# A change to a kernel

A Trainium2 kernel in raw Bass. Each change is traced through the code before it is run; then its result is given, and at the end why.

## The inputs

From the reference program:

~~~python
kernel_name = 'mk_gnn_resnorm_d4_gnn_r64_1f97db'
~~~

The reference program's inputs, by name, type and shape:

~~~text
x: float32 [100000, 96]
src: int32 [50000]
dst: int32 [50000]
edge_weight1: float32 [50000, 1]
L1_gnn_W: float32 [96, 96]
L1_gnn_b: float32 [96]
L1_gnn_prelu_a: float32 [1]
L2_gnn_w2: float32 [2, 96, 96]
L2_gnn_b2: float32 [96]
L2_gnn_w3: float32 [3, 96, 96]
L2_gnn_b3: float32 [96]
L2_gnn_w4: float32 [4, 96, 96]
L2_gnn_b4: float32 [96]
L2_gnn_attn_w: float32 [288, 3]
L2_gnn_attn_b: float32 [3]
L2_gnn_fus_w: float32 [288, 96]
L2_gnn_fus_b: float32 [96]
L2_gnn_bn_gamma: float32 [96]
L2_gnn_bn_beta: float32 [96]
L3_gnn_W_l0: float32 [1, 96]
L3_gnn_b_l0: float32 [96]
L3_gnn_W_l1: float32 [96, 96]
L3_gnn_b_l1: float32 [96]
L3_gnn_W00: float32 [96, 96]
L3_gnn_b00: float32 [96]
L3_gnn_W01: float32 [96, 96]
L3_gnn_b01: float32 [96]
L3_gnn_W10: float32 [96, 96]
L3_gnn_b10: float32 [96]
L3_gnn_W11: float32 [96, 96]
L3_gnn_b11: float32 [96]
~~~

## The kernel

This version passes the check below. Parts that the changes do not touch are left out, as marked.

~~~python
from contextlib import ExitStack
import concourse.bass as bass
from concourse import mybir
P = 128
C = 96
WIDE = C + 4
MIX = 3 * C + 4
GROUP = 14
QUADS = ((0, 4), (4, 4), (8, 4), (12, 2))
EDGE, RAW, WORK, AHEAD = 7, 8, 4, 5
PARTS = ((0, 4), (4, 3))
STEPS = EDGE + 1
LINES = 2
# ... lines 14 to 16 left out
LN_EPS = 1e-5
# ... lines 18 to 25 left out
    def __init__(self, eng, sem):
        self.eng, self.sem, self.count, self.per = eng, sem, 0, None
    def step(self, ins):
        ins.then_inc(self.sem, 1)
        self.count = self.count + 1
    def wait(self):
        self.eng.wait_ge(self.sem, self.count)
def loop(eng, n, body, order=None):
# ... lines 34 to 45 left out
def spread(ap, n):
    return ap.unsqueeze(2).to_broadcast([P, ap.shape[1], n])
class Phase:
    def __init__(self, nc, name, sems):
        self.nc, self.name, self.names = nc, name, sems
    def __enter__(self):
        self.stack = ExitStack()
        self.sems = {s: self.nc.alloc_semaphore(f"{self.name}_{s}") for s in self.names}
        return self
    def sbuf(self, name, shape, dtype=F32):
        return self.stack.enter_context(self.nc.sbuf_tensor(f"{self.name}_{name}", shape, dtype))
    def psum(self, name, shape, dtype=F32):
        return self.stack.enter_context(self.nc.psum_tensor(f"{self.name}_{name}", shape, dtype))
# ... lines 59 to 66 left out
    def __init__(self, nc, name):
        self.sem, self.base = nc.alloc_semaphore(name), 0
def constants(nc, k):
    with Phase(nc, "const", ["made", "loaded"]) as ph:
        made, loaded = ph.sems["made"], ph.sems["loaded"]
        block = ph.block()
# ... lines 73 to 89 left out
def sort_edges(nc, k, name, fields, table, fills=None, maps=None):
    L, E, W = k.L, k.E, len(fields)
    inner, outer = L.bit_length() - 1, (P * L).bit_length() - 1
    full, rem = E // L, E % L
    sems = ["filled", "loaded", "own", "shown", "turned", "copied", "sorted", "stored"]
# ... lines 95 to 110 left out
        block = ph.block()
# ... lines 112 to 133 left out
            def _(pool):
                if fills:
                    fills.pool(ph, pool)
                if maps:
                    maps.pool(ph, pool)
# ... lines 139 to 219 left out
        def _(act):
            for n in range(turns):
                into = along if n % 2 else across
                act.wait_ge(s["turned"], n + 1)
                for w in range(1, W):
                    ins = nc.scalar.activation(into[:, w, :], turned[w][:, 0:L], ACT.Copy)
                ins.then_inc(s["copied"], 1)
class MapScatter:
    SEMS = ["map_made"]
    def __init__(self, nc, k, side, nodes):
        self.nc, self.k, self.side = nc, k, side
        self.node_map = nodes.rearrange("n (m two) -> (n m) two", two=2)
    def buffers(self, ph):
        self.entry = ph.sbuf("entry", [P, self.k.T, 2])
# ... lines 234 to 246 left out
class Side:
    def __init__(self, name, stack, nc, T):
        def sb(what, shape, dtype=F32):
            return stack.enter_context(nc.sbuf_tensor(f"{name}_{what}", shape, dtype))
# ... lines 251 to 270 left out
        after = ph.sbuf("after", [P, 1])
        ends = ph.sbuf("ends", [P, T])
        counts = ph.sbuf("counts", [P, T])
        ones = ph.sbuf("ones", [P, T])
# ... lines 275 to 278 left out
        spare = ph.sbuf("spare", [P, 3])
        spread_key = ph.psum("spread_key", [P, P])
        carried = ph.psum("carried", [P, 1])
        rows = [table[w, 0:k.EP].rearrange("(p t) -> p t", p=P) for w in range(2 if weight is None else 3)]
        n_loaded = 16 * (len(rows) + 1)
        block = ph.block()
# ... lines 285 to 354 left out
        def _(pe):
            pe.wait_ge(s["shown"], 1)
            nc.tensor.transpose(spread_key[:, :], side.key[:, 0:1].to_broadcast([P, P]), k.ident[:, :])\
              .then_inc(s["spread"], 1)
            pe.wait_ge(s["counted"], 1)
            nc.tensor.matmul(carried[:, :], side.carries[:, :], counts[:, T - 1:T], start=True, stop=True)\
              .then_inc(s["carried"], 1)
# ... lines 362 to 364 left out
        block = ph.block()
        @block.gpsimd
        def _(pool):
            maps.pool(ph, pool)
def edge_pass(nc, k, name, side, finish, table, index, weight=None, added=None, scale=None, fix_scale=None,
              meets=None, jobs=()):
    batches = k.T // EDGE
    sets = 1 if jobs else 2
    lag = 2 if jobs else 0
    sems = ["own", "joined", "weighed", "chained", "copied", "tail", "carried", "fixed", "met", "rooted", "inverted"]
# ... lines 375 to 380 left out
        rows = ph.sbuf("rows", [P, WORK, EDGE, C])
# ... lines 382 to 398 left out
        ph.edge = dict(side=side, sums=sums, total=total, scale=scale, batches=batches, sets=sets,
                       tail=tail, fix=fix, carried=carried, fix_scale=fix_scale)
# ... lines 401 to 403 left out
        block = ph.block()
# ... lines 405 to 572 left out
    batches = k.T // EDGE
    sems = ["spread", "kept", "weighed", "bridged", "chained", "scaled", "copied", "carried", "fixed", "met", "rooted",
            "inverted"] + finish.SEMS
# ... lines 576 to 585 left out
        rows = [ph.psum(f"rows{n}", [P, 1024])[:, 0:C * EDGE] for n in range(LINES)]
# ... lines 587 to 590 left out
        ph.edge = dict(side=side, sums=sums, fix=fix, batches=batches)
# ... lines 592 to 594 left out
        block = ph.block()
# ... lines 596 to 665 left out
                nc.vector.tensor_copy(weights, weight[:, :]).then_inc(s["spread"], 1)
            nc.vector.tensor_copy(scales, scale[:, :]).then_inc(s["spread"], 1)
# ... lines 668 to 698 left out
                nc.vector.tensor_copy(weight[:, :], weights).then_inc(s["spread"], 1)
# ... lines 700 to 743 left out
class Rows:
    GROUP, DEPTH, LEAD = 8, 4, 2
    signals = ()
    normed, scaled_by_act, eps_value = False, False, LN_EPS
    width, lag, tail = C, 1, 1
    also = None
    def __init__(self, nc, k, tag, dense, batches, inputs, out, scatter=None):
        self.nc, self.k, self.tag, self.dense = nc, k, tag, dense
        self.first, self.count = batches[0], batches[1] - batches[0]
# ... lines 753 to 760 left out
    def sem(self, ph, name):
        return ph.sems[f"{self.tag}_{name}"]
    def sb(self, ph, name, shape):
        return ph.sbuf(f"{self.tag}_{name}", shape)
# ... lines 765 to 769 left out
    def row_buffers(self, ph):
        self.tiles = {name: self.sb(ph, name, [P, self.DEPTH, self.GROUP, table.shape[1]]) for name, table in self.inputs}
        self.wide_rows = self.sb(ph, "rows", [P, self.DEPTH, self.GROUP, self.width])
        self.rows = self.wide_rows[:, :, :, 0:C]
        if self.normed:
            self.square = self.sb(ph, "square", [P, 2, self.GROUP, C])
# ... lines 776 to 784 left out
    def landed(self, ph, eng, i):
        eng.wait_ge(self.sem(ph, f"loaded{i % self.DEPTH}"), (i // self.DEPTH + 1) * 16 * len(self.inputs))
    def made(self, ph, eng, i):
        eng.wait_ge(self.sem(ph, "ready"), i + 1)
    def what(self, i):
        return self.wide_rows[:, i % self.DEPTH, :, :]
    def store(self, ph, sp, i):
        if self.out is None:
            return
        rows, stored = self.what(i), self.sem(ph, f"stored{i % self.DEPTH}")
        self.made(ph, sp, i)
        start = (self.first + i) * self.GROUP * P
        if self.dense and start + self.GROUP * P > self.out.shape[0]:
            left = max(self.out.shape[0] - start, 0)
# ... lines 799 to 809 left out
    def pieces(self, i):
# ... lines 811 to 813 left out
        left = max(self.out.shape[0] - start, 0)
        return (left >= self.GROUP) + (left % self.GROUP > 0)
    def left(self, ph, eng, i):
        m = i % self.DEPTH
        if self.out is not None:
            eng.wait_ge(self.sem(ph, f"stored{m}"), 16 * sum(self.pieces(j) for j in range(m, i + 1, self.DEPTH)))
        if self.scatter is not None:
            scattered = self.k.scattered[m]
            eng.wait_ge(scattered.sem, scattered.base + 16 * self.GROUP * (i // self.DEPTH + 1))
# ... lines 823 to 866 left out
    def norm_setup(self, ph, dve):
        self.own = Order(dve, self.sem(ph, "own"))
        if self.normed:
            self.nc.vector.memset(self.eps[:, :], self.eps_value).then_inc(self.sem(ph, "spare"), 1)
    def vector_norm(self, ph, dve, q):
        if not self.normed:
            return
        if q % 2 == 0:
            self.centre(ph, dve, q // 2 - 1)
            self.scale(ph, dve, q // 2 - 2)
        else:
            self.vary(ph, dve, q // 2 - 1)
    def filled(self, ph, eng, i):
        eng.wait_ge(self.sem(ph, "filled"), i + 1)
# ... lines 881 to 894 left out
                .then_inc(self.sem(ph, "varied"), 1)
# ... lines 896 to 898 left out
            dve.wait_ge(self.sem(ph, "rooted"), i + 1)
            if i >= 2:
                dve.wait_ge(self.sem(ph, "ready"), i - 1)
# ... lines 902 to 906 left out
                  .then_inc(self.sem(ph, "ready"), 1)
# ... lines 908 to 918 left out
            ins.then_inc(self.sem(ph, "ready"), 1)
# ... lines 920 to 923 left out
                    act.wait_ge(self.sem(ph, "varied"), i - 1)
# ... lines 925 to 927 left out
                act.wait_ge(self.sem(ph, "varied"), i + 1)
                if i >= 2:
                    act.wait_ge(self.sem(ph, "ready"), i - 1)
                nc.scalar.activation(self.root[:, i % 2, :], self.spread[:, i % 2, :], ACT.Sqrt,
                                     bias=self.eps[:, 0:1], scale=1.0 / C).then_inc(self.sem(ph, "rooted"), 1)
    def vector_setup(self, ph, dve): pass
    def vector(self, ph, dve, q): pass
    def vector_end(self, ph, dve): pass
    def scalar_setup(self, ph, act): pass
    def scalar(self, ph, act, q): pass
    def tensor_setup(self, ph, pe): pass
    def tensor(self, ph, pe, q): pass
class Linear(Rows):
    signals = ("summed", "turned", "copied", "product", "taken")
    def __init__(self, nc, k, tag, dense, batches, x, out, sums=None, skip=None, scatter=None, banks=2, turned_by_act=False):
        self.sums, self.skip, self.banks, self.turned_by_act = sums, skip, banks, turned_by_act
        inputs = [("x", x)] + [(n, t) for n, t in (("sums", sums), ("skip", skip)) if t is not None]
        super().__init__(nc, k, tag, dense, batches, inputs, out, scatter)
# ... lines 946 to 951 left out
        self.product = [ph.psum(f"{self.tag}_product{n}", [P, 512])[:, 0:4 * C].rearrange("p (n c) -> p n c", c=C)
                        for n in range(self.banks)]
    def freed(self, ph, sp, i):
        sp.wait_ge(self.sem(ph, "turned"), 2 * i + 2)
        if self.sums is not None:
            sp.wait_ge(self.sem(ph, "summed"), i + 1)
        if self.skip is not None:
            sp.wait_ge(self.sem(ph, "taken"), 2 * i + 2)
    def copy(self, ph, eng, q, act):
# ... lines 961 to 965 left out
        into, what = self.turned_rows[0:C, q % 2, :, :], self.turned[q % self.banks][:, :, :]
# ... lines 967 to 992 left out
            pe.wait_ge(self.sem(ph, "taken"), q - self.banks + 1)
# ... lines 994 to 996 left out
        ins.then_inc(self.sem(ph, "product"), 1)
class GineRows(Linear):
    signals = Linear.signals + ("hidden", "activated")
    after_turn = "hidden"
    def __init__(self, nc, k, tag, dense, batches, x, sources, out, sums=None, skip=None, scatter=None, banks=2,
                 turned_by_act=False, also=None):
        self.normed, self.sources, self.also = skip is not None, sources, also
        super().__init__(nc, k, tag, dense, batches, x, out, sums, skip, scatter, banks, turned_by_act)
    def buffers(self, ph):
        self.linear_buffers(ph)
        self.w0, self.c0 = self.sb(ph, "w0", [C, C]), self.sb(ph, "c0", [C, 1])
        self.w1 = self.sb(ph, "w1", [C + 1, C])
        self.hidden_rows = self.sb(ph, "hidden_rows", [C + 1, 2, 4, P])
        self.hidden = [ph.psum(f"{self.tag}_hidden{n}", [C, 4, P]) for n in range(self.banks)]
# ... lines 1011 to 1018 left out
    def vector_setup(self, ph, dve):
        self.norm_setup(ph, dve)
        self.nc.vector.memset(self.hidden_rows[C:C + 1, :, :, :], 1.0).then_inc(self.sem(ph, "spare"), 1)
        self.add(ph, dve, 0)
    def vector(self, ph, dve, q):
# ... lines 1024 to 1028 left out
        if 0 <= q < 2 * self.count:
# ... lines 1030 to 1032 left out
            into, what = self.rows[:, m, g0:g0 + 4, :], self.product[q % self.banks][:, :, :]
            dve.wait_ge(self.sem(ph, "product"), q + 1)
            if self.skip is None:
                nc.vector.tensor_scalar(into, what, 0.0, None, ALU.max).then_inc(self.sem(ph, "taken"), 1)
# ... lines 1037 to 1039 left out
                  .then_inc(self.sem(ph, "taken"), 1)
            if q % 2:
                dve.wait_ge(self.sem(ph, "taken"), q + 1)
                dve.sem_inc(self.sem(ph, "filled" if self.normed else "ready"), 1)
        self.vector_norm(ph, dve, q)
    def scalar_setup(self, ph, act):
        act.wait_ge(self.sem(ph, "setup"), 64)
        act.wait_ge(self.sem(ph, "spare"), 1 + self.normed)
# ... lines 1048 to 1054 left out
                act.wait_ge(self.sem(ph, "product"), s - 1)
# ... lines 1056 to 1060 left out
        pe.wait_ge(self.sem(ph, "spare"), 1 + self.normed)
# ... lines 1062 to 1074 left out
class GcnRows(Linear):
    normed, width, after_turn = True, WIDE, "product"
    def __init__(self, nc, k, tag, dense, batches, x, W, b, slope, out, sums=None, scatter=None, turned_by_act=False):
        self.W, self.b, self.slope = W, b, slope
        super().__init__(nc, k, tag, dense, batches, x, out, sums, None, scatter, 2, turned_by_act)
    def buffers(self, ph):
        self.linear_buffers(ph)
        self.w, self.a = self.sb(ph, "w", [C + 1, C]), self.sb(ph, "a", [P, 1])
        self.low = self.sb(ph, "low", [P, 2, 4, C])
        if self.sums is not None:
            self.scaled = self.sb(ph, "scaled", [P, self.GROUP, C])
            self.factor = self.sb(ph, "factor", [P, self.GROUP])
# ... lines 1087 to 1091 left out
    def freed(self, ph, sp, i):
        super().freed(ph, sp, i)
        sp.wait_ge(self.sem(ph, "filled"), i + 1)
# ... lines 1095 to 1108 left out
    def vector_setup(self, ph, dve):
        self.norm_setup(ph, dve)
        self.nc.vector.memset(self.turned_rows[C:C + 1, :, :, :], 1.0).then_inc(self.sem(ph, "spare"), 1)
        dve.wait_ge(self.sem(ph, "setup"), 48)
        self.add(ph, dve, 0)
    def vector(self, ph, dve, q):
# ... lines 1115 to 1119 left out
        if 0 <= q < 2 * self.count:
# ... lines 1121 to 1123 left out
            low, what = self.low[:, q % 2, :, :], self.product[q % self.banks][:, :, :]
            dve.wait_ge(self.sem(ph, "product"), q + 1)
            if q >= 2:
                dve.wait_ge(self.sem(ph, "taken"), q - 1)
            self.own.step(nc.vector.tensor_scalar(low, what, 0.0, self.a[:, 0:1], ALU.min, ALU.mult))
            self.own.wait()
            nc.vector.scalar_tensor_tensor(self.rows[:, m, g0:g0 + 4, :], what, 0.0, low, ALU.max, ALU.add)\
              .then_inc(self.sem(ph, "taken"), 1)
            if q % 2:
                dve.wait_ge(self.sem(ph, "taken"), q + 1)
# ... lines 1134 to 1138 left out
                dve.sem_inc(self.sem(ph, "filled"), 1)
        self.vector_norm(ph, dve, q)
    def scalar_setup(self, ph, act):
        act.wait_ge(self.sem(ph, "spare"), 2)
    def scalar(self, ph, act, q):
        if self.turned_by_act:
            self.copy(ph, act, q + 2, True)
        self.scalar_norm(ph, act, q)
    def tensor_setup(self, ph, pe):
        pe.wait_ge(self.sem(ph, "setup"), 48)
        pe.wait_ge(self.sem(ph, "spare"), 2)
# ... lines 1150 to 1154 left out
class ChebRows(Rows):
    SLOTS = 2
    def __init__(self, nc, k, tag, dense, batches, sources, out, part_in=None, part_out=False, gram=None, turns=1,
                 side=None, copies=("act",)):
        self.sources = [(f"term{power}", table, power) for power, table in sources]
        self.part_in, self.part_out, self.gram, self.turns, self.copies = part_in, part_out, gram, turns, copies
        self.side = side
        self.narrow = part_in is not None
        self.signals = ("turned", "taken", "moved", "product", "scored", "exponent", "summed") + tuple(
            f"copied{j}" for j in range(len(sources)))
# ... lines 1165 to 1174 left out
    def buffers(self, ph):
        if self.part_out:
            self.tiles = {name: self.sb(ph, name, [P, self.DEPTH, self.GROUP, table.shape[1]]) for name, table in self.inputs}
            self.mixed = self.sb(ph, "mixed", [P, self.DEPTH, self.GROUP, MIX])
# ... lines 1179 to 1191 stand in the diff
        sp.wait_ge(self.sem(ph, "turned"), (2 * i + 2) * len(self.sources))
        if not self.part_out:
            sp.wait_ge(self.sem(ph, "ready"), i + 1)
    def made(self, ph, eng, i):
        if self.part_out:
# ... lines 1197 to 1199 left out
    def what(self, i):
        return self.mixed[:, i % self.DEPTH, :, :] if self.part_out else super().what(i)
    def copy(self, ph, eng, q, act):
# ... lines 1203 to 1205 left out
        for j in range(n):
            if (self.copies[j] == "act") == act:
                u = q * n + j
                eng.wait_ge(self.sem(ph, "turned"), u + 1)
                if q >= 2:
                    eng.wait_ge(self.sem(ph, "product"), (q - 1) * 4)
                into, what = self.turned_rows[0:C, q % 2, j, :, :], self.turned[u % self.turns][:, :, :]
                if act:
                    self.nc.scalar.activation(into, what, ACT.Copy).then_inc(self.sem(ph, f"copied{j}"), 1)
                else:
                    self.nc.vector.tensor_copy(into, what).then_inc(self.sem(ph, f"copied{j}"), 1)
    def vector_setup(self, ph, dve):
        self.norm_setup(ph, dve)
        self.nc.vector.memset(self.turned_rows[C:C + 1, :, :, :, :], 1.0).then_inc(self.sem(ph, "spare"), 1)
        if not self.part_out:
            self.nc.vector.memset(self.wide_rows[:, :, :, C:WIDE], 1.0).then_inc(self.sem(ph, "spare"), 1)
    def vector(self, ph, dve, q):
        self.copy(ph, dve, q + 1, False)
        i = q // 2
        if self.part_out:
            if 0 <= q < 2 * self.count:
# ... lines 1227 to 1229 left out
                for c in (1, 3):
                    dve.wait_ge(self.sem(ph, "product"), 4 * q + c + 1)
                    self.nc.vector.tensor_copy(self.mixed[:, m, q % 2 * 4 + c, :], self.product[c][:, 0:MIX])\
                        .then_inc(self.sem(ph, "moved"), 1)
            return
        if self.narrow and 0 <= q < 2 * self.count:
            self.landed(ph, dve, i)
            for c in range(4):
                into = self.mixed[:, i % self.DEPTH, q % 2 * 4 + c, :]
                dve.wait_ge(self.sem(ph, "product"), 4 * q + c + 1)
                self.nc.vector.tensor_tensor(into, into, self.product[c][:, 0:MIX], ALU.add)\
                    .then_inc(self.sem(ph, "taken"), 1)
        if q % 2 == 0:
            self.scores(ph, dve, i - 1)
        else:
            self.mix(ph, dve, i - 1)
    def scores(self, ph, dve, i):
        if 0 <= i < self.count:
            nc, m = self.nc, self.mixed_slot(i)
            self.taken_all(ph, dve, i)
            logits = self.mixed[:, m, :, 3 * C:3 * C + 3]
            if i:
                dve.wait_ge(self.sem(ph, "scored"), i)
            if i >= 2:
                dve.wait_ge(self.sem(ph, "ready"), i - 1)
# ... lines 1255 to 1260 left out
            nc.vector.tensor_tensor(self.score[:, i % 2, :, :], logits, spread(self.most[:, :], 3), ALU.subtract)\
              .then_inc(self.sem(ph, "scored"), 1)
    def taken_all(self, ph, eng, i):
        if self.part_out:
            eng.wait_ge(self.sem(ph, "taken"), 4 * i + 4)
            eng.wait_ge(self.sem(ph, "moved"), 4 * i + 4)
        else:
            eng.wait_ge(self.sem(ph, "taken"), 8 * i + 8)
    def taken_one(self, ph, eng, q, c):
        if self.part_out:
            eng.wait_ge(self.sem(ph, "moved" if c % 2 else "taken"), 2 * q + c // 2 + 1)
        else:
            eng.wait_ge(self.sem(ph, "taken"), 4 * q + c + 1)
    def mix(self, ph, dve, i):
        if 0 <= i < self.count:
            nc, own, m, r = self.nc, self.own, self.mixed_slot(i), i % self.DEPTH
            score, rows = self.score[:, i % 2, :, :], self.rows[:, r, :, :]
            at = slice((self.first + i) * self.GROUP, (self.first + i + 1) * self.GROUP)
            mask = self.mask[:, i % 2, :] if self.dense else self.side.is_end[:, at]
            dve.wait_ge(self.sem(ph, "exponent"), i + 1)
            own.step(nc.vector.tensor_reduce(self.most[:, :], score, AX_X, ALU.add))
            own.wait()
            own.step(nc.vector.reciprocal(self.most[:, :], self.most[:, :]))
            own.wait()
            own.step(nc.vector.tensor_tensor(self.most[:, :], self.most[:, :], mask, ALU.mult))
            own.wait()
            own.step(nc.vector.tensor_tensor(score, score, spread(self.most[:, :], 3), ALU.mult))
            if i >= self.DEPTH:
# ... lines 1289 to 1304 stand in the diff
            into, first = self.gram
            dve.wait_ge(self.sem(ph, "summed"), self.count)
            what = self.sum[:, 0:C + 1]
            if first:
                self.own.step(self.nc.vector.tensor_copy(into, what))
            else:
                self.own.step(self.nc.vector.tensor_tensor(into, into, what, ALU.add))
            self.own.wait()
    def scalar_setup(self, ph, act):
        act.wait_ge(self.sem(ph, "spare"), 1 if self.part_out else 2)
    def scalar(self, ph, act, q):
        nc = self.nc
        self.copy(ph, act, q + 1, True)
        if not self.narrow and 0 <= q < 2 * self.count:
            i = q // 2
            m, slots = self.mixed_slot(i), self.DEPTH if self.part_out else self.SLOTS
            if q % 2 == 0 and i >= slots:
                if self.part_out:
                    self.left(ph, act, i - slots)
                else:
                    act.wait_ge(self.sem(ph, "ready"), i - slots + 1)
            for c in ((0, 2) if self.part_out else range(4)):
                act.wait_ge(self.sem(ph, "product"), 4 * q + c + 1)
                nc.scalar.activation(self.mixed[:, m, q % 2 * 4 + c, :], self.product[c][:, 0:MIX], ACT.Copy)\
                  .then_inc(self.sem(ph, "taken"), 1)
        i = q // 2 - 1
        if not self.part_out and q % 2 == 0 and 0 <= i < self.count:
            act.wait_ge(self.sem(ph, "scored"), i + 1)
            nc.scalar.activation(self.score[:, i % 2, :, :], self.score[:, i % 2, :, :], ACT.Exp)\
              .then_inc(self.sem(ph, "exponent"), 1)
    def tensor_setup(self, ph, pe):
        pe.wait_ge(self.sem(ph, "spare"), 1 if self.part_out else 2)
    def turn(self, ph, pe, q, j):
        n = len(self.sources)
        if j < n and 0 <= q < 2 * self.count:
# ... lines 1340 to 1342 left out
            if u >= self.turns:
                before = u - self.turns
                pe.wait_ge(self.sem(ph, f"copied{before % n}"), before // n + 1)
# ... lines 1346 to 1349 left out
    def tensor(self, ph, pe, q):
        nc, n = self.nc, len(self.sources)
        valid = 0 <= q < 2 * self.count
        if valid:
            for j in range(n):
                pe.wait_ge(self.sem(ph, f"copied{j}"), q + 1)
        for c in range(4):
            self.turn(ph, pe, q + 1, c)
            if not valid:
                continue
            if q:
                self.taken_one(ph, pe, q - 1, c)
            into = self.product[c][:, 0:MIX]
            for j, (_, _, power) in enumerate(self.sources):
                rows = C + 1 if power == 0 else C
                start = self.from_column(power)
                ins = nc.tensor.matmul(into[:, start:], self.turned_rows[0:rows, q % 2, j, c, :],
                                       self.k.folded[0:rows, power, start:MIX], start=(j == 0), stop=(j == n - 1),
                                       skip_group_check=True)
            ins.then_inc(self.sem(ph, "product"), 1)
        i = q // 2 - 2
        if not self.part_out and q % 2 == 1 and 0 <= i < self.count:
            pe.wait_ge(self.sem(ph, "ready"), i + 1)
# ... lines 1373 to 1378 left out
class StartRows(Rows):
    normed, scaled_by_act, width = True, True, WIDE
    eps_value = LN_EPS / (1.0 + ALPHA / THETA) ** 2
    def __init__(self, nc, k, tag, batches, x, sums, out):
        super().__init__(nc, k, tag, True, batches, [("x", x), ("sums", sums)], out)
    def buffers(self, ph):
        self.row_buffers(ph)
    def freed(self, ph, sp, i):
        sp.wait_ge(self.sem(ph, "filled"), 2 * i + 2)
    def vector_setup(self, ph, dve):
        self.norm_setup(ph, dve)
    def vector(self, ph, dve, q):
        nc, i = self.nc, q // 2
        if q % 2 == 0 and 0 <= i < self.count:
            m = i % self.DEPTH
            if i >= self.DEPTH:
                self.left(ph, dve, i - self.DEPTH)
            self.landed(ph, dve, i)
            nc.vector.scalar_tensor_tensor(self.rows[:, m, :, :], self.tiles["sums"][:, m, :, :], 1.0 / (THETA + ALPHA),
                                           self.tiles["x"][:, m, :, 0:C], ALU.mult, ALU.add)\
              .then_inc(self.sem(ph, "filled"), 1)
            nc.vector.tensor_copy(self.wide_rows[:, m, :, C:WIDE], self.tiles["x"][:, m, :, C:WIDE])\
              .then_inc(self.sem(ph, "filled"), 1)
# ... lines 1402 to 1440 stand in the diff
        self.scalar_norm(ph, act, q)
class ChannelNormRows(Linear):
    normed, after_turn = True, "product"
    def __init__(self, nc, k, tag, dense, batches, x, mid, out, scaled_by_act):
        self.scaled_by_act = scaled_by_act
        super().__init__(nc, k, tag, dense, batches, mid, out, skip=x)
    def buffers(self, ph):
        self.linear_buffers(ph)
# ... lines 1449 to 1458 left out
    def vector_setup(self, ph, dve):
        self.norm_setup(ph, dve)
    def vector(self, ph, dve, q):
        i, m = q // 2, q // 2 % self.DEPTH
        if 0 <= q < 2 * self.count:
# ... lines 1464 to 1467 left out
            dve.wait_ge(self.sem(ph, "product"), q + 1)
            self.nc.vector.tensor_tensor(self.rows[:, m, g0:g0 + 4, :], self.product[q % self.banks][:, :, :],
                                         self.tiles["skip"][:, m, g0:g0 + 4, 0:C], ALU.add)\
                .then_inc(self.sem(ph, "taken"), 1)
            if q % 2:
                dve.wait_ge(self.sem(ph, "taken"), q + 1)
                dve.sem_inc(self.sem(ph, "centred"), 1)
        self.vector_norm(ph, dve, q)
    def scalar_setup(self, ph, act):
        act.wait_ge(self.sem(ph, "spare"), 1)
    def scalar(self, ph, act, q):
        self.copy(ph, act, q + 2, True)
        self.scalar_norm(ph, act, q)
# ... lines 1481 to 1488 left out
def own_rows(nc, k, name, table, index, out, degree, jobs):
    batches = k.T // EDGE
    sems = ["kept"] + [f"stored{h}" for h in range(RAW)]
    width = table.shape[1]
    with Phase(nc, name, sems + [n for job in jobs for n in job.SEMS]) as ph:
        s = ph.sems
        raw = ph.sbuf("raw", [P, RAW, EDGE, width])
        into = out[0:k.EP, :].rearrange("(p t) c -> p t c", p=P)
        for job in jobs:
            job.buffers(ph)
        block = ph.block()
# ... lines 1500 to 1532 left out
def run_jobs(block, ph, jobs, steps, vector_first=None):
# ... lines 1534 to 1546 left out
    def _(act):
        for job in jobs:
            job.scalar_setup(ph, act)
        for b in range(steps):
            for job in jobs:
                for q in share(job, b, steps):
                    job.scalar(ph, act, q)
    @block.tensor
    def _(pe):
        for job in jobs:
            job.tensor_setup(ph, pe)
        for b in range(steps):
            for job in jobs:
                for q in share(job, b, steps):
                    job.tensor(ph, pe, q)
def slot_rows(nc, k, name, slots, beside=()):
    jobs = (slots,) + tuple(beside)
    with Phase(nc, name, [n for job in jobs for n in job.SEMS]) as ph:
        for job in jobs:
            job.buffers(ph)
        block = ph.block()
# ... lines 1568 to 1579 left out
        def _(pool):
            slots.pool_run(ph, pool)
        run_jobs(block, ph, jobs, steps)
    slots.count_scatters()
class Finish:
    SEMS = []
    def buffers(self, ph, k): pass
# ... lines 1587 to 1590 left out
    def vector(self, ph, dve, b): pass
# ... lines 1592 to 1608 left out
class Residual:
    SEMS = [f"residual{w}" for w in range(WORK)]
    LEAD = WORK - 1
    def __init__(self, nc, k, rows):
        self.nc, self.batches = nc, k.T // EDGE
        self.rows = rows[0:k.EP, :].rearrange("(p t) c -> p t c", p=P)
    def buffers(self, ph):
        self.res = ph.sbuf("res", [P, WORK, EDGE, C])
# ... lines 1617 to 1627 left out
class Store(Finish):
# ... lines 1629 to 1631 left out
    def __init__(self, nc, k, out):
        self.nc, self.k, self.table = nc, k, out
        self.out = out[0:k.EP, :].rearrange("(p t) c -> p t c", p=P)
# ... lines 1635 to 1651 left out
class StoreHop(Store):
    SEMS = Store.SEMS + Residual.SEMS
    copies = 1
    def __init__(self, nc, k, out, residual=None):
        super().__init__(nc, k, out)
        self.residual = Residual(nc, k, residual) if residual is not None else None
    def buffers(self, ph, k):
        if self.residual:
            self.residual.buffers(ph)
# ... lines 1661 to 1667 left out
class ScatterHop(Finish):
    SEMS = Residual.SEMS
    def __init__(self, nc, k, out, residual):
        self.nc, self.k, self.out = nc, k, out
        self.residual = Residual(nc, k, residual)
    def buffers(self, ph, k):
        self.residual.buffers(ph)
        self.start = [arrivals.base for arrivals in k.scattered]
# ... lines 1676 to 1703 left out
class WidenRows:
    SLOTS = 3
    SEMS = ["wide_made", "wide_loaded0", "wide_loaded1", "wide_loaded2", "wide_stored0", "wide_stored1", "wide_stored2"]
    def __init__(self, nc, k, x, out):
        self.nc, self.k, self.x, self.out = nc, k, x, out
    def buffers(self, ph):
        self.rows = ph.sbuf("wide_rows", [P, self.SLOTS, GROUP, WIDE])
        self.last = ph.sbuf("wide_last", [P, GROUP, WIDE])
# ... lines 1712 to 1722 left out
    def issue(self, ph, sp):
        s, k, slots = ph.sems, self.k, self.SLOTS
# ... lines 1725 to 1743 left out
        before = (batches - 1) // slots * 16 + 16
# ... lines 1745 to 1749 left out
class FillRows:
    SEMS = ["fill_made", "fill_stored"]
    def __init__(self, nc, fills):
        self.nc, self.fills = nc, fills
    def buffers(self, ph):
        self.tiles = []
        for n, (table, values) in enumerate(self.fills):
            rows = table.shape[0] // P
            per = max(d for d in range(1, rows + 1) if rows % d == 0 and d * table.shape[1] <= 4096)
            self.tiles.append((ph.sbuf(f"fill{n}", [P, per, table.shape[1]]), per, rows // per, values))
# ... lines 1760 to 1808 left out
        def _(act):
            act.wait_ge(s["degrees"], 1)
            nc.scalar.activation(root[:, :], deg[:, :], ACT.Sqrt).then_inc(s["rooted"], 1)
# ... lines 1812 to 1867 left out
        def _(act):
            act.wait_ge(s["degrees"], 1)
            nc.scalar.activation(root[:, :, :], deg[:, :, :], ACT.Sqrt).then_inc(s["rooted"], 1)
class Features:
    SEMS = ["f_loaded", "f_turned", "f_relu", "f_product", "f_biased", "f_stored0", "f_stored1"]
    def __init__(self, nc, k, W0, b0, W1, b1, out, batches):
        self.nc, self.k, self.sources = nc, k, (W0, b0, W1, b1)
        self.out = out.rearrange("(p t) c -> p t c", p=P)
        self.first, self.count = batches[0], batches[1] - batches[0]
        self.steps = range(self.count * len(QUADS))
    def buffers(self, ph):
        self.w0, self.c0 = ph.sbuf("f_w0", [C, 1]), ph.sbuf("f_c0", [C, 1])
        self.w1, self.c1 = ph.sbuf("f_w1", [C, C]), ph.sbuf("f_c1", [P, C])
        self.hidden = ph.sbuf("f_hidden", [C, 2, 4, P])
        self.made = ph.sbuf("f_made", [P, 2, GROUP, C])
        self.turned = ph.psum("f_turned", [C, 4, P])
        self.product = ph.psum("f_product", [P, 4, C])
    def sync_setup(self, ph, sp):
        W0, b0, W1, b1 = self.sources
        loaded = ph.sems["f_loaded"]
# ... lines 1888 to 1903 left out
    def vector_setup(self, ph, dve):
        dve.wait_ge(ph.sems["f_loaded"], 64)
# ... lines 1906 to 1914 left out
    def scalar_setup(self, ph, act):
        act.wait_ge(ph.sems["f_loaded"], 64)
# ... lines 1917 to 1948 left out
def fold_weights(nc, k, w, b, attn_w, attn_b, fus_w, fus_b, folded):
# ... lines 1950 to 1955 left out
    with Phase(nc, "fold", ["loaded", "own", "turned", "copied", "combined", "multiplied", "folded"]) as ph:
# ... lines 1957 to 1960 left out
        left = ph.sbuf("left", [C, 3, 3, C + 1])
        extra = ph.sbuf("extra", [C + 1, MIX])
        turned = ph.psum("turned", [C, C])
        product = ph.psum("product", [C + 1, 512])
        block = ph.block()
        @block.sync
        def _(sp):
# ... lines 1968 to 1972 left out
            for i in range(3):
                sp.dma_start(right[:, i, 0:C], fus_w[i * C:(i + 1) * C, :]).then_inc(s["loaded"], 16)
                with nc.allow_non_contiguous_dma(reason="small"):
                    sp.dma_start(right[:, i, C:C + 3], attn_w[i * C:(i + 1) * C, :]).then_inc(s["loaded"], 16)
                    sp.dma_start(left[:, 0, i, C:C + 1], b[i].rearrange("(c o) -> c o", o=1)).then_inc(s["loaded"], 16)
                sp.dma_start(extra[C:C + 1, i * C:(i + 1) * C], fus_b.rearrange("(o c) -> o c", o=1))\
                  .then_inc(s["loaded"], 16)
                n += 64
            sp.dma_start(extra[C:C + 1, 3 * C:3 * C + 3], attn_b.rearrange("(o c) -> o c", o=1)).then_inc(s["loaded"], 16)
            sp.wait_ge(s["loaded"], n + 16)
        n_loaded = 16 * (len(made) + 13)
        @block.vector
        def _(dve):
# ... lines 1986 to 1989 left out
            dve.wait_ge(s["loaded"], n_loaded)
# ... lines 1991 to 1994 left out
            for j in range(4):
# ... lines 1996 to 2007 left out
                dve.sem_inc(s["combined"], 1)
# ... lines 2009 to 2014 left out
                else:
                    nc.vector.tensor_copy(folded[0:M, j, lo:MIX], product[0:M, lo:MIX]).then_inc(s["folded"], 1)
            dve.wait_ge(s["folded"], 4)
        @block.tensor
        def _(pe):
            pe.wait_ge(s["loaded"], n_loaded)
            for n in range(len(made)):
                if n:
                    pe.wait_ge(s["copied"], n)
                nc.tensor.transpose(turned[:, :], raw[:, n, :], k.ident[0:C, 0:C]).then_inc(s["turned"], 1)
# ... lines 2025 to 2041 left out
def partial_rows(k, table, tile, load):
    start = k.NP - P * GROUP
    full, rem = (k.N - start) // GROUP, (k.N - start) % GROUP
    pairs = [(tile[0:full, :, :], table[start:start + full * GROUP, :].rearrange("(p g) c -> p g c", g=GROUP))]
    if rem:
        pairs.append((tile[full:full + 1, 0:rem, :],
                      table[start + full * GROUP:k.N, :].rearrange("(p g) c -> p g c", p=1)))
    return [(a, b) if load else (b, a) for a, b in pairs]
# ... lines 2050 to 2061 stand in the diff
        def _(sp):
            with nc.allow_non_contiguous_dma(reason="one column of 96"):
                sp.dma_start(given[:, 0:1], gamma.rearrange("(c o) -> c o", o=1)).then_inc(s["loaded"], 16)
                sp.dma_start(given[:, 1:2], beta.rearrange("(c o) -> c o", o=1)).then_inc(s["loaded"], 16)
            sp.wait_ge(s["loaded"], 32)
        @block.vector
        def _(dve):
# ... lines 2069 to 2079 left out
            dve.sem_inc(s["varied"], 1)
            dve.wait_ge(s["rooted"], 1)
            dve.wait_ge(s["loaded"], 32)
            own.step(nc.vector.reciprocal(square, root))
            own.wait()
            own.step(nc.vector.tensor_tensor(square, square, given[:, 0:1], ALU.mult))
            own.wait()
            own.step(nc.vector.tensor_tensor(shift, mean, square, ALU.mult))
# ... lines 2088 to 2099 stand in the diff
            own.wait()
        @block.scalar
# ... lines 2102 to 2112 stand in the diff
        self.N, self.E = N, E
        turn = EDGE * RAW * P
        self.EP, self.NP = -(-E // turn) * turn, -(-N // pair) * pair
        self.T = self.EP // P
        self.L = 1 << (self.T - 1).bit_length()
        assert P <= self.L <= 512
        assert self.NP - P * GROUP < N and self.EP > E and N < NOWHERE and self.NP > N + P
        def sb(what, shape, dtype=F32):
            return stack.enter_context(nc.sbuf_tensor(what, shape, dtype))
# ... lines 2122 to 2136 left out
        self.s_hop = sb("s_hop", [P, self.T])
        self.s_first = sb("s_first", [P, self.T])
        self.s_second = sb("s_second", [P, self.T])
        self.s_gcn = sb("s_gcn", [P, self.T])
        self.fix_hop = sb("fix_hop", [P, 3])
# ... lines 2142 to 2148 stand in the diff
        self.affine = sb("affine", [C, 2])
        self.centring = sb("centring", [C, C])
def graph_layers(nc, out, x, src, dst, edge_weight, W, b, slope, w2, b2, w3, b3, w4, b4, attn_w, attn_b,
                 fus_w, fus_b, gamma, beta, W_l0, b_l0, W_l1, b_l1, W00, b00, W01, b01, W10, b10, W11, b11):
    with ExitStack() as stack:
# ... lines 2154 to 2157 left out
        EP, NP = k.EP, k.NP
# ... lines 2159 to 2161 left out
        x2, x2_slots, conv, conv_slots = x2_all[0:NP, :], x2_all[NP:NP + EP, :], conv_all[0:NP, :], conv_all[NP:NP + EP, :]
# ... lines 2163 to 2165 left out
        hop_sums, mid = table("hop_sums", NP, C), table("mid", NP, WIDE)
        x3_all = table("x3", NP + EP, C)
        x3, x3_slots = x3_all[0:NP, :], x3_all[NP:NP + EP, :]
        part = table("part", EP, MIX)
        x1_slots, mid_slots = (table(n, EP, WIDE) for n in ("x1_slots", "mid_slots"))
# ... lines 2171 to 2194 left out
        batches, slots = NP // (P * Rows.GROUP), (0, EP // (P * Rows.GROUP))
# ... lines 2196 to 2215 left out
        propagate("cheb2", cheb_b, cheb_a, k.i_cheb,
                  (ChebRows(nc, k, "base", True, high, [(0, x2)], mid, gram=(total, False)),))
        propagate("cheb3", cheb_c, cheb_b, k.i_cheb,
                  (ChebRows(nc, k, "put", False, slots, [(0, x2_slots)], part, part_out=True, turns=2, copies=("dve",)),))
        sources = [(1, cheb_a), (2, cheb_b), (3, cheb_c)]
        slot_rows(nc, k, "cheb_slots", ChebRows(nc, k, "ends", False, slots, sources, mid_slots, part_in=part,
                                                gram=(total, False), turns=2, side=by_dst, copies=("act", "act", "act")))
        batch_norm(nc, k, gamma, beta)
# ... lines 2224 to 2230 stand in the diff
                                                 banks=1),
                  (GineRows(nc, k, "base", True, low, conv, second, out, skip=x3, banks=1, turned_by_act=True),))
        edge_pass(nc, k, "gine2", by_dst, Store(nc, k, sums2), conv_all, k.i_near, added=feats,
                  jobs=(GineRows(nc, k, "base", True, high, conv, second, out, skip=x3, turned_by_act=True),))
        slot_rows(nc, k, "gine2_slots", GineRows(nc, k, "ends", False, slots, conv_slots, second, None, sums=sums2,
                                                 skip=x3_slots, scatter=(by_dst, out, k.N - 1)))
# ... lines 2237 to 2256 left out
~~~

## The check

Each version is built for the chip and then run in the instruction-level simulator with its race detector on. The run must end, and the outputs must be finite and agree with the reference within bounds. A version can fail by a data race, a semaphore race, a deadlock, NaN or inf, wrong values, a read of memory that it has not written, or a refusal by the build. The simulator fills memory that was never written with NaN and refuses most reads of bytes that still belong to an earlier tile.

## Change 1, to the kernel above

~~~diff
--- before.py
+++ after.py
@@ -1179,13 +1179,15 @@
         else:
             self.row_buffers(ph)
             self.mixed = self.tiles["part"] if self.narrow else self.sb(ph, "mixed", [P, self.SLOTS, self.GROUP, MIX])
-            self.score, self.most, self.mask = (self.sb(ph, "score", [P, 2, self.GROUP, 3]),
-                                                self.sb(ph, "most", [P, self.GROUP]), self.sb(ph, "mask", [P, 2, self.GROUP]))
-            self.part = self.sb(ph, "weighted", [P, 2, self.GROUP, C])
-            self.sum = ph.psum(f"{self.tag}_sum", [C, 512])
+            self.most, self.mask = self.sb(ph, "most", [P, self.GROUP]), self.sb(ph, "mask", [P, 2, self.GROUP])
+            shared = ph.psum(f"{self.tag}_sum", [P, 512])
+            self.sum = shared[0:C, 0:P]
+            self.score = shared[:, P:P + 2 * self.GROUP * 3].rearrange("p (n g s) -> p n g s", n=2, s=3)
         self.turned_rows = self.sb(ph, "turned_rows", [C + 1, 2, len(self.sources), 4, P])
         self.turned = [ph.psum(f"{self.tag}_turned{n}", [C, 4, P]) for n in range(self.turns)]
-        self.product = [ph.psum(f"{self.tag}_product{n}", [P, 512]) for n in range(4)]
+        banks = ph.psum(f"{self.tag}_product", [P, 4, 512])
+        self.product = [banks[:, n, :] for n in range(4)]
+        self.weighted = banks[:, :, MIX + 4:MIX + 4 + 2 * C].rearrange("p n (two c) -> p n two c", c=C)
     def mixed_slot(self, i):
         return i % (self.DEPTH if self.narrow or self.part_out else self.SLOTS)
     def freed(self, ph, sp, i):
@@ -1289,16 +1291,19 @@
                 self.left(ph, dve, i - self.DEPTH)
                 dve.wait_ge(self.sem(ph, "summed"), i - self.DEPTH + 1)
             own.wait()
-            def weighted(n):
-                return self.mixed[:, m, :, n * C:(n + 1) * C], spread(score[:, :, n], C)
-            own.step(nc.vector.tensor_tensor(rows, *weighted(0), ALU.mult))
-            own.step(nc.vector.tensor_tensor(self.part[:, 0, :, :], *weighted(1), ALU.mult))
-            own.step(nc.vector.tensor_tensor(self.part[:, 1, :, :], *weighted(2), ALU.mult))
-            own.wait()
-            own.step(nc.vector.tensor_tensor(rows, rows, self.part[:, 0, :, :], ALU.add))
-            own.wait()
-            own.step(nc.vector.tensor_tensor(rows, rows, self.part[:, 1, :, :], ALU.add))
-            own.wait()
+            def pairs(ap):
+                return ap.rearrange("p (n two) c -> p n two c", two=2)
+            def by_score(into, n):
+                own.step(nc.vector.tensor_tensor(
+                    into, pairs(self.mixed[:, m, :, n * C:(n + 1) * C]),
+                    score[:, :, n].rearrange("p (n two) -> p n two", two=2).unsqueeze(3).to_broadcast([P, 4, 2, C]),
+                    ALU.mult))
+            by_score(pairs(rows), 0)
+            for n in (1, 2):
+                by_score(self.weighted, n)
+                own.wait()
+                own.step(nc.vector.tensor_tensor(pairs(rows), pairs(rows), self.weighted, ALU.add))
+                own.wait()
             dve.sem_inc(self.sem(ph, "ready"), 1)
     def vector_end(self, ph, dve):
         if self.gram is not None:
@@ -1402,39 +1407,6 @@
         self.vector_norm(ph, dve, q)
     def filled(self, ph, eng, i):
         eng.wait_ge(self.sem(ph, "filled"), 2 * i + 2)
-    def scalar_setup(self, ph, act):
-        act.wait_ge(self.sem(ph, "spare"), 1)
-    def scalar(self, ph, act, q):
-        self.scalar_norm(ph, act, q)
-class NormRows(Rows):
-    signals = ("scaled", "moved")
-    normed = True
-    def __init__(self, nc, k, tag, dense, batches, x, mid, out):
-        super().__init__(nc, k, tag, dense, batches, [("x", x), ("mid", mid)], out)
-    def buffers(self, ph):
-        self.row_buffers(ph)
-        self.mid = self.tiles["mid"][:, :, :, 0:C]
-    def wide(self, n):
-        return self.k.coefficients[:, n, :].unsqueeze(1).to_broadcast([P, self.GROUP, C])
-    def freed(self, ph, sp, i):
-        sp.wait_ge(self.sem(ph, "filled"), i + 1)
-    def vector_setup(self, ph, dve):
-        self.norm_setup(ph, dve)
-    def vector(self, ph, dve, q):
-        nc, i = self.nc, q // 2
-        if q % 2 == 0 and 0 <= i < self.count:
-            m = i % self.DEPTH
-            mid, rows = self.mid[:, m, :, :], self.rows[:, m, :, :]
-            self.landed(ph, dve, i)
-            nc.vector.tensor_tensor(mid, mid, self.wide(0), ALU.mult).then_inc(self.sem(ph, "scaled"), 1)
-            dve.wait_ge(self.sem(ph, "scaled"), i + 1)
-            nc.vector.tensor_tensor(mid, mid, self.wide(1), ALU.add).then_inc(self.sem(ph, "moved"), 1)
-            if i >= self.DEPTH:
-                self.left(ph, dve, i - self.DEPTH)
-            dve.wait_ge(self.sem(ph, "moved"), i + 1)
-            nc.vector.scalar_tensor_tensor(rows, mid, 0.0, self.tiles["x"][:, m, :, 0:C], ALU.max, ALU.add)\
-              .then_inc(self.sem(ph, "filled"), 1)
-        self.vector_norm(ph, dve, q)
     def scalar_setup(self, ph, act):
         act.wait_ge(self.sem(ph, "spare"), 1)
     def scalar(self, ph, act, q):
@@ -2050,12 +2022,11 @@
 def row_of(vector):
     return vector.rearrange("(o c) -> o c", o=1).to_broadcast([P, vector.shape[0]])
 def batch_norm(nc, k, gamma, beta):
-    with Phase(nc, "batch", ["loaded", "own", "rooted", "varied", "ready", "wide"]) as ph:
+    with Phase(nc, "batch", ["loaded", "own", "rooted", "varied"]) as ph:
         s = ph.sems
         given = ph.sbuf("given", [C, 2])
         moment = ph.sbuf("moment", [C, 4])
         diagonal = ph.sbuf("diagonal", [C, 2, C])
-        wide = ph.psum("wide_rows", [P, 512])
         mean, square, root, shift = (moment[:, n:n + 1] for n in range(4))
         block = ph.block()
         @block.sync
@@ -2088,12 +2059,6 @@
             own.wait()
             own.step(nc.vector.tensor_tensor(shift, given[:, 1:2], shift, ALU.subtract))
             own.wait()
-            own.step(nc.vector.tensor_scalar(diagonal[:, 0, :], k.ident[0:C, 0:C], square, None, ALU.mult))
-            own.step(nc.vector.tensor_scalar(diagonal[:, 1, :], k.ident[0:C, 0:C], shift, None, ALU.mult))
-            own.wait()
-            dve.sem_inc(s["ready"], 1)
-            dve.wait_ge(s["wide"], 1)
-            own.step(nc.vector.tensor_copy(k.coefficients[:, :, :].rearrange("p a c -> p (a c)"), wide[:, 0:2 * C]))
             own.step(nc.vector.tensor_copy(k.affine[:, 0:1], square))
             own.step(nc.vector.tensor_copy(k.affine[:, 1:2], shift))
             own.step(nc.vector.tensor_scalar(k.centring[:, :], k.ident[0:C, 0:C], -1.0 / C, None, ALU.add))
@@ -2102,11 +2067,6 @@
         def _(act):
             act.wait_ge(s["varied"], 1)
             nc.scalar.activation(root, square, ACT.Sqrt).then_inc(s["rooted"], 1)
-        @block.tensor
-        def _(pe):
-            pe.wait_ge(s["ready"], 1)
-            nc.tensor.matmul(wide[:, 0:2 * C], k.ones[0:C, :], diagonal[:, :, :].rearrange("c a n -> c (a n)"),
-                             start=True, stop=True).then_inc(s["wide"], 1)
 class Resident:
     def __init__(self, nc, stack, N, E):
         pair = 4 * GROUP * P
@@ -2142,7 +2102,6 @@
         self.fix_gcn = sb("fix_gcn", [P, 1])
         self.folded = sb("folded", [C + 1, 4, MIX])
         self.sums = sb("channel_sums", [C, C + 1])
-        self.coefficients = sb("coefficients", [P, 2, C])
         self.gathered = [Arrivals(nc, f"gathered{h}") for h in range(RAW)]
         self.scattered = [Arrivals(nc, f"scattered{m}") for m in range(WORK)]
         self.fix_added = Arrivals(nc, "fix_added")
@@ -2224,7 +2183,7 @@
         first, second = (W00, b00, W01, b01), (W10, b10, W11, b11)
         sums1, sums2 = hop_b, cheb_a
         slot_rows(nc, k, "cheb_norm", ChannelNormRows(nc, k, "x3", True, (0, batches), x2, mid, x3, True),
-                  (NormRows(nc, k, "ends", False, slots, x2_slots, mid_slots, x3_slots),))
+                  (ChannelNormRows(nc, k, "ends", False, slots, x2_slots, mid_slots, x3_slots, False),))
         edge_pass(nc, k, "gine1", by_dst, Store(nc, k, sums1), x3_all, k.i_near, added=feats,
                   jobs=(GineRows(nc, k, "conv", True, (0, batches), x3, first, conv, turned_by_act=True),))
         slot_rows(nc, k, "gine1_slots", GineRows(nc, k, "ends", False, slots, x3_slots, first, conv_slots, sums=sums1,
~~~

### Trace

1. Hunks in order.
 - ChebRows.buffers: SBUF `score` and `weighted` go. A PSUM tile `shared` [P,512] holds `sum` in columns 0..127 and `score` in 128..175. The four product tiles become one `banks` [P,4,512], with `weighted` at columns 296..487 of each bank.
 - mix: two of the three products and the two adds now use `self.weighted` in PSUM.
 - NormRows is removed.
 - batch_norm: the `wide` PSUM tile, the semaphores `ready` and `wide`, the matmul and the coefficients copy go.
 - Resident: `coefficients` goes.
 - cheb_norm: the "ends" job becomes ChannelNormRows with `scaled_by_act` False.

2. Shapes.
 - MIX = 3*96+4 = 292, so `weighted` starts at MIX+4 = 296 and ends at 296+192 = 488, below 512.
 - It becomes [P,4,2,96], eight rows of 96, matching GROUP = 8.
 - `pairs(rows)` and `pairs(mixed[...])` are [P,4,2,96], and the score operand broadcasts to [P,4,2,C].
 - The score region is 2*8*3 = 48 columns, 128..175, clear of the gram's 0..96.
 - Every pattern has at most three free dimensions and no two regions share bytes.

3. Are the operands legal? The Trainium skill's PSUM page allows VectorE one tensor input from PSUM.
 - `by_score` reads `mixed` (SBUF) and `score` (PSUM).
 - The add reads `rows` (SBUF) and `weighted` (PSUM).
 - The score scaling reads `score` (PSUM) and `most` (SBUF).
 - In `scores`, `logits` and `most` are both SBUF.
 - ACT's Exp has one PSUM input and a float32 output. GpSimd touches none of these in the printed lines. Each instruction has at most one PSUM input and writes fp32.

4. Order of the new mix on DVE itself.
 - `by_score(pairs(rows), 0)` and `by_score(self.weighted, 1)` are stepped, then `own.wait()` covers both before the add reads them.
 - The add is waited on before `by_score(self.weighted, 2)` overwrites the buffer, and that write is waited on before its add.
 - A last wait precedes `sem_inc ready`. Within DVE, read-after-write and write-after-read are both held.

5. Now PE against DVE on the product banks. Does anything keep a matmul out of bank c while mix touches `weighted` in it? Take the "ends" job (`narrow`), q = 3, i = 1.
 - DVE waits for `product` 4*3+c+1 = 13..16, adds each product into mixed and increments `taken` to 16. It then calls `mix(0)`.
 - mix(0) waits for `exponent` >= 1, which comes from ACT after `scored` 1. It then writes and reads `weighted` across all four banks.
 - PE at q = 4 waits for copied0..2 >= 5 and, through `taken_one(q-1 = 3, c)`, for `taken` >= 13..16. It then issues the matmul into `self.product[c][:, 0:MIX]`.
 - `copied` is made by ACT at its own q = 3 (`copy(q + 1)`), needing `turned` and `product` (q-1)*4 = 12 for q = 4. Neither depends on mix(0).
 - So once DVE has finished the adds of q = 3, PE may write banks 0..3 just as mix(0) runs. `ready`, incremented at the end of mix(0), is read by PE only for the gram at tensor q = 5, later than these matmuls.

6. The reverse direction: could the product wait hold mix back? DVE's last product wait before mix(0) is 16, the q = 3 matmuls. Those of q = 4 are not waited for until vector q = 4, after mix(0). The pair is unordered both ways. The same holds at q = 5 with mix(1), and at each middle trip. At the last trips, q = 2*count makes `valid` false, so PE writes nothing more to these banks.

7. In the "base" job (not narrow), ACT takes the product. PE q = 4 waits for ACT's `taken`, and DVE's mix(0) enters no PE wait before that matmul. It is unordered here too, and this job runs in cheb2 before the slot pass.

8. Does disjoint columns save it? The PSUM page says two engines on one bank and quadrant at once raise PSUM_COLLISION even at disjoint columns, and that guarding must be by bank. Columns 0..291 and 296..487 lie in the same bank and span all quadrants. Before the change `part` was in SBUF, so this pair did not exist.

9. The shared bank of sum and score.
 - PE's gram for i = 0 is issued at tensor q = 5 after `ready` >= 1.
 - DVE issues scores(1) at vector q = 4, directly after mix(0) at q = 3 raised `ready`. It waits for `scored` 1 and nothing on `summed`.
 - ACT's Exp(1) waits only for `scored` 2. The gram matmul writes the same bank as the score accesses, again with no order.
 - `summed` is waited for only when i >= DEPTH = 4, at i-4+1, inside mix, which does not cover the newest gram.

10. ACT against DVE on score: Exp(i) follows `scored`, and mix(i) follows `exponent`. So this pair is ordered.

11. Written bits: a first matmul in bank c clears bits but not data, so `weighted` keeps its values on the chip. The gram's accumulation bits are untouched by DVE and ACT writes. No wrong value follows from bits.

12. The batch_norm removal: waits on `ready` and `wide` go together with their increments and the PE block. `diagonal` stays allocated, unused in the printed lines. `affine` and `centring` are still written by DVE. `coefficients` was read only by the removed NormRows in the printed code.

13. The new "ends" ChannelNormRows: `mid_slots` has WIDE columns like `mid`, and x2_slots feeds `skip`, read at 0:C. Both slot tables hold EP rows. Its PSUM is two product banks plus turned tiles from `linear_buffers`, which is partly left out. The bank total beside "x3" cannot be formed. The False scaling route was used by NormRows, though its lines are partly left out.

14. Weighing. Arithmetic, shapes and DVE order hold. The new accesses put VectorE into banks that TensorE writes, with no wait in either direction (steps 5, 7 and 9). The first is met in cheb2's base job, when mix(0) meets the q = 4 matmuls or the gram meets scores. The unseen bank total is a lesser risk. The forecast is a PSUM bank conflict reported as a data race, with some chance that only byte overlaps are judged.

Verdict before the run: it fails with a data race (chance of passing: 35 in 100).

### Result

The version failed with a data race.

~~~text
PsumBankConflict: PSUM bank conflict (core 0): DVE WRITE(cheb1_base_product) and the earlier PE WRITE(cheb1_base_product) both use PSUM bank 4, partitions 0-31, and nothing orders them: the earlier instruction is PE instruction #3499 and engine DVE is only synchronized with PE instructions through #3486.
Prior Instruction I-58672 :  PE Matmult wait:S[cheb1_base_taken]>=13 out=[dt.float32@cheb1_base_product_set:[[2048, 128], [1, 292]]] in=[dt.float32@folded_set:[[1168, 97], [1, 292]], dt.float32@cheb1_base_turned_rows_set:[[1024, 97], [1, 128]]] start_tensor_calc=True stop_tensor_calc=True tile_size=(128, 128) tile_position=(0, 0)  update:S[cheb1_base_product]++1
Current Instruction I-56218 : DVE TensorTensor out=[dt.float32@cheb1_base_product_set+296:[[2048, 128], [512, 4], [1, 192]]] in=[dt.float32@cheb1_base_mixed_set+96:[[4672, 128], [292, 8], [1, 96]], dt.float32@cheb1_base_sum_set+129:[[512, 128], [3, 8], [0, 96]]] op=AluOpType.mult  update:S[cheb1_base_own]++1
~~~

## Trying a fix

Steps 7 and 8 found this, in cheb1's base job rather than cheb2's: the PE write behind taken>=13 is q = 4, c = 0, and DVE's multiply at product+296 shares bank 4. Step 9's score beside the gram is the same slip. Both buffers must leave banks PE writes.

~~~diff
--- before.py
+++ after.py
@@ -1181,12 +1181,11 @@
             self.mixed = self.tiles["part"] if self.narrow else self.sb(ph, "mixed", [P, self.SLOTS, self.GROUP, MIX])
             self.most, self.mask = self.sb(ph, "most", [P, self.GROUP]), self.sb(ph, "mask", [P, 2, self.GROUP])
-            shared = ph.psum(f"{self.tag}_sum", [P, 512])
-            self.sum = shared[0:C, 0:P]
-            self.score = shared[:, P:P + 2 * self.GROUP * 3].rearrange("p (n g s) -> p n g s", n=2, s=3)
+            self.score = self.sb(ph, "score", [P, 2, self.GROUP, 3])
+            self.weighted = self.sb(ph, "weighted", [P, self.GROUP // 2, 2, C])[:, :, :, :]
+            self.sum = ph.psum(f"{self.tag}_sum", [C, 512])
         self.turned_rows = self.sb(ph, "turned_rows", [C + 1, 2, len(self.sources), 4, P])
         self.turned = [ph.psum(f"{self.tag}_turned{n}", [C, 4, P]) for n in range(self.turns)]
         banks = ph.psum(f"{self.tag}_product", [P, 4, 512])
         self.product = [banks[:, n, :] for n in range(4)]
-        self.weighted = banks[:, :, MIX + 4:MIX + 4 + 2 * C].rearrange("p n (two c) -> p n two c", c=C)
     def mixed_slot(self, i):
         return i % (self.DEPTH if self.narrow or self.part_out else self.SLOTS)
~~~

Score and weighted no longer touch PSUM, so mix, scores and Exp meet neither the product matmuls nor the gram. One weighted buffer is half the old part, and these phases held the full one before, so SBUF should fit. The waits in mix already cover its reuse. The single banks tile and pairs remain. The main risk is hidden behind this fault: the second ChannelNormRows job, whose left-out lines have not been tested in simulation by this run. Chance of passing: 84 in 100.

The patched version passed the check.

The pass confirms that the race ends once `score` and `weighted` are in SBUF, and that the second `ChannelNormRows` job builds and agrees in the simulator; the patched version was not run on a chip. It cures the fault by moving the scratch out of the banks shared with TensorE and adds no wait. "Both buffers must leave banks PE writes" is too strong: waits in both directions could also order them. Given up is the PSUM placement: `score` is back at full size and `weighted` takes half of the old `part`.

## Why change 1 failed

What decides is the bank, not the columns: accesses by two engines to one PSUM bank and quadrant need an order. That rule comes from the message and the Trainium skill's PSUM page. A chip could be harmed too, whenever the two accesses coincide: the page says that colliding VectorE writes are mostly dropped. Before the change `part` and `score` lay in SBUF, so no such order was needed.

The trace in hindsight. The forecast was right. Step 7 decided it for the base job, with step 8 giving the bank rule.

Step 14, "met in cheb2's base job": the run stopped earlier, in cheb1's base job. Its call is in left-out lines, so the placing was a guess.

Step 9, "`summed` is waited for only when i >= DEPTH": `vector_end` also waits for it, at `self.count`. That wait does not protect scores(1), so the conflict of gram and score stands, though no run reached it. The patched version lacks it, since `score` is in SBUF.

The trace missed a third pair: in the base job, ACT's product copies at q = 3 against mix(0) in the same banks.

The result settles step 14's doubt: the checker judges banks, not only bytes. Step 13's bank total rested on left-out lines; the patched version's pass shows that it fits.

To carry over. When scratch for VectorE moves from SBUF into spare columns of a PSUM bank that TensorE fills, look for an order, direct or through a chain of waits, between every scratch access and every access by another engine to the same bank and 32-partition quadrant: TensorE's matmuls, and ScalarE's reads as well. Disjoint columns give no protection.
